# A change to a kernel

A Trainium2 kernel in raw Bass. Each change is traced through the code before it is run; then its result is given, and at the end why.

## The kernel

This version passes the check below. Parts that the changes do not touch are left out, as marked.

~~~python
from contextlib import ExitStack
import concourse.bass as bass
from concourse import mybir
F32 = mybir.dt.float32
I32 = mybir.dt.int32
BF16 = mybir.dt.bfloat16
ALU = mybir.AluOpType
ACT = mybir.ActivationFunctionType
AX = mybir.AxisListType
P = 128
NEG = -9.0e15
EPS = 1e-5
# ... lines 13 to 19 left out
SORTED = 48
TIES = 24
OPEN = 256
def scope(nc, ctx):
    def sb(name, shape, dt=F32):
        return ctx.enter_context(nc.sbuf_tensor(name, shape, dt))
    def ps(name, shape, dt=F32):
        return ctx.enter_context(nc.psum_tensor(name, shape, dt))
    def sem(name):
        return ctx.enter_context(nc.semaphore(name))
# ... lines 30 to 50 left out
def while_over(eng, flag, least, times, body):
# ... lines 52 to 54 left out
    with eng.If(eng.snap(flag) > least):
        with eng.Fori(0, side):
            with eng.If(eng.snap(flag) > least):
                with eng.Fori(0, side):
                    with eng.If(eng.snap(flag) > least):
                        with eng.Fori(0, side):
                            with eng.If(eng.snap(flag) > least):
                                body()
# ... lines 63 to 69 stand in the diff
        self.width = width
        self.scalars = sb("scalars", [P, len(self.NAMES), 2])
# ... lines 72 to 92 left out
    def one(self, name, k):
        return self.scalars[:, self.NAMES.index(name), k:k + 1]
# ... lines 95 to 101 left out
    def sort_tops(self, eng, n_seg):
        def tops(k):
            return self.cand[k][:, 0:n_seg, :].rearrange("p a b -> p (a b)")
# ... lines 105 to 117 left out
        eng.tensor_copy(self.both("whole"), self.both("total"))
    def solve_sorted(self, eng):
        both, one = self.both, self.one
        last, tau = self.sorted[:, :, SORTED - 1], self.sorted[:, :, SORTED]
        tops = [self.sorted[:, k, 0:SORTED] for k in range(2)]
# ... lines 123 to 148 left out
        both, one = self.both, self.one
# ... lines 150 to 157 left out
        step = FIRST_STEP
# ... lines 159 to 213 left out
        both = self.both
# ... lines 215 to 244 left out
        eng.tensor_scalar(both("scale"), both(strict), 2.0 ** -24, 1.0 - 2.0 ** -24, ALU.mult, ALU.add)
# ... lines 246 to 252 left out
        def one(name):
            return self.one(name, k)
# ... lines 255 to 274 left out
        step = FIRST_STEP
# ... lines 276 to 319 left out
        eng.tensor_scalar(one("scale"), one("strict"), 2.0 ** -24, 1.0 - 2.0 ** -24, ALU.mult, ALU.add)
# ... lines 321 to 349 left out
        eng.match_replace(out=self.work[:, :], in_to_replace=self.hits[:, 8 * n:8 * n + 8], in_values=src,
                          imm_value=BIG_E)
    def drop_ties(self, eng):
        eng.match_replace(out=self.work[:, ::-1], in_to_replace=self.drops[:, :], in_values=self.work[:, ::-1],
                          imm_value=-1.0)
# ... lines 355 to 358 left out
    def select(self, eng, k, e_pad, kind, flag, regs, both_ways):
        def another():
            self.another_round(eng, k, e_pad[:, 0:self.width])
            spread_flags(eng, [self.round])
            load_flag(eng, self.round, flag, regs)
        def more_ties():
# ... lines 365 to 372 left out
            load_flag(eng, self.round, flag, regs)
        def divide():
            if both_ways:
                self.find_drops(eng, k)
            self.find_ties(eng, k)
            self.mark_ties(eng, 0, e_pad)
# ... lines 379 to 385 stand in the diff
                self.mark_ties(eng, 0, e_pad)
            eng.drain()
            if both_ways:
                self.drop_ties(eng)
            with eng.If(eng.snap(flag) > 1):
# ... lines 391 to 412 left out
def layer0(nc, d, dims, H, ident):
    N, NP, T = dims
    PAIRS = T // 2
    CH = 512
    SEGS = [-(-NP // g) for g in SEG]
    NC = -(-NP // CH)
# ... lines 419 to 424 stand in the diff
        sb, ps, sem = scope(nc, ctx)
        qT = sb("qT", [DA, NP])
        kT = sb("kT", [P, NP])
        XT = sb("XT", [P, NP])
        XR = [sb(f"XR{i}", [P, T, P + 1]) for i in range(3)]
        adj = [sb(f"adj{i}", [P, NP]) for i in range(2)]
        e = [[sb(f"e{b}{k}", [P, NP + 8]) for k in range(2)] for b in range(2)]
# ... lines 432 to 439 stand in the diff
        W3T = sb("W3T", [P, DA])
# ... lines 441 to 450 stand in the diff
        accA = ps("accA", [P, P])
        xz = ps("xz", [P, 4, P])
        xt, zp = xz[:, 0:2, :], xz[:, 2:4, :]
# ... lines 454 to 456 left out
        adj_loaded = [sem(f"l0_adj_loaded{i}") for i in range(2)]
        adj_free = sem("l0_adj_free")
# ... lines 459 to 462 left out
        e_ready = sem("l0_e_ready")
        flags_ready, flagT_ready = sem("l0_flags_ready"), sem("l0_flagT_ready")
# ... lines 465 to 478 stand in the diff
        def seq(step, p, slot):
            return (p + step * PAIRS) * 2 + slot
        def over_pairs(eng, pair, tail=1):
            with eng.Fori(0, (PAIRS - tail) // 2) as pp:
                pair(pp * 2, 0, tail)
# ... lines 484 to 489 stand in the diff
            @block.sync
            def _(eng):
                eng.dma_start(XR[0][:, :, 0:P], d["x_rows"]).then_inc(loaded, 16)
                eng.dma_start(H[:, :, :], d["x_rows"]).then_inc(loaded, 16)
                eng.dma_start(XT[:, :], d["x_t"]).then_inc(loaded, 16)
                eng.dma_start(W1T[:, :], d["W1T"]).then_inc(loaded, 16)
                eng.dma_start(W2T[:, :], d["W2T"]).then_inc(loaded, 16)
# ... lines 497 to 511 stand in the diff
                eng.drain()
                eng.affine_select(out=ident[:, :], in_=ident[:, :], compare_op=ALU.not_equal, fill=1.0,
                                  base=0, pattern=[[-1, P]], channel_multiplier=1)
                eng.drain()
                eng.sem_inc(consts, 1)
                eng.wait_ge(loaded, 16 * N_LOADS)
                for step in range(2):
                    eng.wait_ge(lg_free, 2 + step * STEP_CH + PROJ)
                    def give_q(p, k):
                        eng.wait_ge(qs_free, seq(step, p, k) + 1)
# ... lines 522 to 564 stand in the diff
                eng.sem_inc(qs_free, 2)
                eng.sem_inc(wT_free, 2)
                eng.wait_ge(loaded, 16 * N_LOADS)
# ... lines 568 to 574 stand in the diff
                        eng.wait_ge(lg_free, n + 1)
                        eng.matmul(lg[n % 2][0:DA, 0:rhs.shape[1]], lhsT, rhs, start=True, stop=True)\
                           .then_inc(lg_ready, 1)
                    def logits(p, k):
                        eng.wait_ge(qs_ready, seq(step, p, k) + 1)
                        for c in range(NC):
                            n = chunk(step, p, k, c)
                            bank = chunk(step, 0, k, c) % 2
                            sl = cols(c, N)
                            eng.wait_ge(lg_free, n + 1)
                            eng.matmul(lg[bank][:, 0:sl.stop - sl.start], qs[k][:, :], kT[:, sl],
# ... lines 586 to 611 stand in the diff
                        def turn(c):
                            sl = cols(c)
                            for j in range(sl.start // P, sl.stop // P):
                                o = j * P - sl.start
                                mm = eng.transpose(tr[(k * NC + c) % 2][:, o:o + P],
                                                   e[b][k][:, j * P:(j + 1) * P], ident[:, :])
                            mm.then_inc(tr_ready, 1)
                        turn(0)
                        for c in range(NC):
# ... lines 621 to 623 left out
                            if c == 0:
                                eng.wait_ge(rowA_ready, t + 1)
                            sl = cols(c)
                            for j in range(sl.start // P, sl.stop // P):
                                o = j * P - sl.start
                                mm = eng.matmul(accA[:, :], wT[(k * NC + c) % 2][:, o:o + P], xa[:, j, 0:P],
                                                start=(j == 0), stop=(j == T - 1))
                            if c == NC - 1:
                                mm.then_inc(accA_ready, 1)
                                eng.drain()
                                eng.sem_inc(wT_free, 1)
# ... lines 635 to 667 stand in the diff
                        eng.wait_ge(lg_free, 2 + step * STEP_CH + c + 1)
                        project(1, W2T[:, :], h1[:, cols(c)], c)
                    for c in range(NC):
                        project(2, W3T[:, :], XT[:, cols(c)], c)
                    eng.wait_ge(lg_free, 2 + step * STEP_CH + PROJ)
                    for p in range(2):
                        logits(p, 0)
# ... lines 675 to 686 stand in the diff
                        eng.wait_ge(lg_ready, n + 1)
                        sl = cols(c)
                        eng.activation(dst[:, sl], lg[n % 2][0:DA, 0:sl.stop - sl.start], ACT.Copy)\
                           .then_inc(lg_free, 1)
                    def copy_logits(p, b, k):
                        for c in range(NC):
                            sl = cols(c, N)
                            eng.wait_ge(lg_ready, chunk(step, p, k, c) + 1)
                            eng.activation(e[b][k][:, sl], lg[chunk(step, 0, k, c) % 2][:, 0:sl.stop - sl.start],
                                           ACT.Copy).then_inc(lg_free, 1)
                    def exps(p, b, k):
                        eng.wait_ge(negmax_ready, seq(step, p, k) + 1)
                        eng.activation(e[b][k][:, 0:N], e[b][k][:, 0:N], ACT.Exp, bias=negmax[k],
                                       accum_out=total[k])
                    def exp_tops(p):
                        eng.wait_ge(tops_ready, turn_of(step, p) + 1)
                        for k in range(2):
                            tops = (find.sorted[:, k, :] if step == 0 else
                                    find.cand[k][:, 0:SEGS[1], :].rearrange("p a b -> p (a b)"))
# ... lines 706 to 717 stand in the diff
                            sl = cols(c)
                            n = t * NC + c
                            eng.wait_ge(tr_ready, n + 1)
                            eng.wait_ge(wT_free, n + 1)
                            eng.activation(wT[(k * NC + c) % 2][:, 0:sl.stop - sl.start],
# ... lines 723 to 759 stand in the diff
                            project(which, dst, c)
                    for k in range(2):
                        copy_logits(0, 0, k)
                    for k in range(2):
                        exps(0, 0, k)
# ... lines 765 to 771 stand in the diff
                kinds = [eng.alloc_register(f"tile_flag{k}") for k in range(2)]
# ... lines 773 to 776 left out
                find.set_constants(eng)
# ... lines 778 to 780 left out
                eng.sem_inc(zeroed, 1)
                for step in range(2):
                    def tops(p, b, k):
                        eng.wait_ge(lg_free, 2 + chunk(step, p, k, NC - 1) + 1)
                        eng.memset(gate[:, :], 0.0)
                        segment_tops(eng, e[b][k][:, 0:N], N, find.cand[k], SEG[step])
                        eng.drain()
                        eng.tensor_reduce(rowmax[k], find.cand[k][:, 0:SEGS[step], 0], AX.X, ALU.max)
                        eng.drain()
                        eng.tensor_scalar(negmax[k], rowmax[k], -1.0, None, ALU.mult).then_inc(negmax_ready, 1)
                    def give_tops():
# ... lines 792 to 794 left out
                        eng.sem_inc(tops_ready, 1)
                    def search(p):
                        eng.wait_ge(e_ready, turn_of(step, p) + 1)
                        eng.memset(gate[:, :], 0.0)
                        if step == 0:
                            find.solve_sorted(eng)
                        else:
                            find.solve_halving(eng, SEGS[1])
                        eng.sem_inc(flags_ready, 1)
                    def read_flags(p):
                        eng.wait_ge(flagT_ready, turn_of(step, p) + 1)
                        eng.tensor_reduce(find.flag_int[:, :], flagT[:, :, :], AX.X, ALU.max)
                        eng.drain()
                        for k in range(2):
                            eng.reg_load(kinds[k], find.flag_int[0:1, k:k + 1])
# ... lines 810 to 850 stand in the diff
    eng.tensor_reduce(stat[:, :], x[:, :, :], AX.X, ALU.add)
# ... lines 852 to 860 left out
    eng.tensor_scalar(stat[:, :], stat[:, :], 1.0 / P, EPS, ALU.mult, ALU.add).then_inc(var_ready, 1)
# ... lines 862 to 870 left out
def normalize(nc, d, dims, H):
    N, NP, T = dims
    with ExitStack() as ctx:
        sb, ps, sem = scope(nc, ctx)
# ... lines 875 to 903 left out
def graph_sums(nc, d, dims, H, ident, diag, epm, negs):
    N, NP, T = dims
    HEADS = 3
    BUFS = 4
    with ExitStack() as ctx:
        sb, ps, sem = scope(nc, ctx)
# ... lines 910 to 912 left out
        adj = [sb(f"g_adj{i}", [P, NP]) for i in range(BUFS)]
# ... lines 914 to 917 left out
        WT = sb("gat_WT_s", [P, HEADS, P])
        av = sb("gat_a_s", [P, HEADS, 2])
        V = sb("V", [P, 3, HEADS])
# ... lines 921 to 933 left out
        adj_loaded = [sem(f"g_adj_loaded{i}") for i in range(BUFS)]
        adj_free = sem("g_adj_free")
# ... lines 936 to 943 left out
        NC = -(-T // 4)
# ... lines 945 to 950 left out
        with nc.Block() as block:
            @block.sync
            def _(eng):
                eng.dma_start(WT[:, :, :], d["gat_WT"]).then_inc(loaded, 16)
                eng.dma_start(av[:, :, :], d["gat_a"]).then_inc(loaded, 16)
                def load(r, q):
                    t = r * BUFS + q
                    eng.wait_ge(adj_free, t + 1)
                    eng.dma_start(adj[q][:, :], d["adjT"][bass.ds(t * P, P), :]).then_inc(adj_loaded[q], 16)
# ... lines 960 to 964 left out
            def _(eng):
                eng.sem_inc(adj_free, BUFS)
                eng.sem_inc(mask_free, 2)
                for c in range(NC):
                    if c >= 2:
                        eng.wait_ge(hT_ready, c - 1)
                    for j in range(4 * c, min(4 * c + 4, T)):
                        mm = eng.transpose(tp[c % 2][:, (j % 4) * P:(j % 4 + 1) * P], H[:, j, :], ident[:, :])
                    mm.then_inc(hT_turned, 1)
                eng.wait_ge(loaded, 32)
                for h in range(HEADS):
                    mm = eng.matmul(vp[:, h, :], WT[:, h, :], av[:, h, :], start=True, stop=True)
                mm.then_inc(v_summed, 1)
                eng.wait_ge(hT_ready, NC)
                eng.wait_ge(v_ready, 1)
                for j in range(T):
                    mm = eng.matmul(yp[:, j, :], hT[:, j * P:(j + 1) * P], V[:, :, :].rearrange("p a b -> p (a b)"),
                                    start=True, stop=True)
                mm.then_inc(y_summed, 1)
                eng.wait_ge(y_ready, 1)
                eng.wait_ge(ones_ready, 1)
                def tile(r, q):
# ... lines 987 to 989 left out
                    for j in range(T):
                        mm = eng.matmul(sp[k], H[:, j, :], adj[q][:, j * P:(j + 1) * P],
                                        start=(j == 0), stop=(j == T - 1))
                    mm.then_inc(adj_free, 1)
# ... lines 994 to 1001 left out
                    eng.sem_inc(sums_ready, 1)
                    eng.sem_inc(mask_free, 1)
                over_tiles(eng, tile)
            @block.scalar
            def _(eng):
                eng.sem_inc(sums_copied, 2)
                for c in range(NC):
                    n = min(512, NP - c * 512)
                    eng.wait_ge(hT_turned, c + 1)
                    eng.activation(hT[:, c * 512:c * 512 + n], tp[c % 2][:, 0:n], ACT.Copy).then_inc(hT_ready, 1)
                def copy_sums(r, q):
# ... lines 1013 to 1018 left out
                    eng.sem_inc(sums_copied, 1)
                over_tiles(eng, copy_sums)
            @block.vector
            def _(eng):
                eng.memset(ones[:, :], 1.0).then_inc(ones_ready, 1)
                eng.wait_ge(v_summed, 1)
                for part in range(3):
                    mm = eng.tensor_copy(V[:, part, :], vp[:, :, part % 2])
                mm.then_inc(v_ready, 1)
# ... lines 1028 to 1061 left out
def attention(nc, d, dims, H, ident, epm, negs):
    N, NP, T = dims
    HEADS = 3
    PAIRS = T // 2
    NC = -(-NP // 512)
    PER_PAIR = 2 * HEADS * NC
    BANKS = 6
    RING = 6
    LEAD = BANKS - 1
    order = [(k, h) for k in range(2) for h in range(HEADS)]
    with ExitStack() as ctx:
        sb, ps, sem = scope(nc, ctx)
        EB = sb("EB", [P, 2 * HEADS, NP])
        adj = [sb(f"a_adj{i}", [P, NP]) for i in range(2)]
        adjT = sb("a_adjT", [P, NP])
# ... lines 1077 to 1079 left out
        W = sb("gat_W_s", [P, HEADS, P])
# ... lines 1081 to 1083 left out
        negmax = [sb(f"a_negmax{i}", [P, 1]) for i in range(HEADS)]
        den = [sb(f"a_den{i}", [P, 1]) for i in range(HEADS)]
        inv = [sb(f"a_inv{i}", [P, 1]) for i in range(HEADS)]
        rows = sb("a_rows", [P, P])
# ... lines 1088 to 1096 left out
        adj_loaded = [sem(f"a_adj_loaded{i}") for i in range(2)]
# ... lines 1098 to 1102 left out
        inv_ready = sem("a_inv_ready")
# ... lines 1104 to 1118 left out
        def seq(p, n):
            return p * 2 * HEADS + n
        def chunk(p, g):
            return p * PER_PAIR + g
        def over_pairs(eng, pair):
            pair(0, True, False)
            with eng.Fori(1, PAIRS - 1) as p:
                pair(p, False, False)
            pair(PAIRS - 1, False, True)
# ... lines 1128 to 1194 left out
                def turn_rows(p, n):
                    q = seq(p, n)
                    eng.wait_ge(rows_ready, q + 1)
                    if order[n][1] == 0:
                        eng.wait_ge(sup_copied, p * 2 + order[n][0])
                    eng.wait_ge(rowsT_ready, q)
                    eng.transpose(rt, rows[:, :], ident[:, :]).then_inc(rt_ready, 1)
# ... lines 1202 to 1211 left out
                def pair(p, first, last):
                    for g in range(PER_PAIR):
                        n, c = g // NC, g % NC
                        if g + LEAD < PER_PAIR or not last:
                            turn(p, g + LEAD, first and g + LEAD < PER_PAIR, c == 0 and not (first and g == 0))
                        before = None if first and n == 0 else (p, n - 1) if n else (p - 1, len(order) - 1)
                        if before is not None and c == 3:
                            turn_rows(*before)
                        if before is not None and c == NC - 1:
                            project(*before)
                        eng.wait_ge(pT_ready, chunk(p, g) + 1)
                        if c == 0 and before is not None:
                            eng.wait_ge(rows_ready, seq(p, n))
                        for j in blocks(c):
                            mm = eng.matmul(acc[:, :], pT[g % RING][:, (j % 4) * P:(j % 4 + 1) * P],
                                            H[:, j, :], start=(j == 0), stop=(j == T - 1))
                        mm.then_inc(acc_ready if c == NC - 1 else pT_free, 1)
# ... lines 1229 to 1249 left out
                def copy_rows(p, n):
                    eng.wait_ge(acc_ready, seq(p, n) + 1)
                    eng.wait_ge(inv_ready, seq(p, n) + 1)
                    eng.activation(rows[:, :], acc[:, :], ACT.Copy, scale=inv[order[n][1]][:, :])\
                       .then_inc(rows_ready, 1)
# ... lines 1255 to 1267 left out
                def pair(p, first, last):
                    for n in range(len(order)):
                        before = None if first and n == 0 else (p, n - 1) if n else (p - 1, len(order) - 1)
                        if before is not None:
                            copy_rows(*before)
                        if n + 2 < len(order) or not last:
                            exp(p, n + 2)
                        if before is not None:
                            copy_turned(*before)
# ... lines 1277 to 1347 left out
                def pair(p, first, last):
                    for n in range(len(order)):
                        if n + 2 < len(order) or not last:
                            logits(p, n + 2, first and n == 0)
                        inverse(p, n)
                        weigh(p, n, first)
# ... lines 1354 to 1356 left out
def gates_and_output(nc, d, dims, H, ident, diag):
    N, NP, T = dims
    PAIRS = T // 2
    G = 4
    with ExitStack() as ctx:
        sb, ps, sem = scope(nc, ctx)
# ... lines 1363 to 1397 left out
        with nc.Block() as block:
# ... lines 1399 to 1430 left out
            def _(eng):
                eng.wait_ge(loaded, 16 * 12)
                eng.wait_ge(ones_ready, 1)
                def sums(p, b):
# ... lines 1435 to 1438 left out
                    RZ, NN = slice(0, 2 * P), slice(2 * P, 3 * P)
# ... lines 1440 to 1508 left out
def program(nc, d, dims):
    N, NP, T = dims
    with ExitStack() as ctx:
        sb, ps, sem = scope(nc, ctx)
        H = sb("H", [P, T, P])
        ident = sb("ident", [P, P])
# ... lines 1515 to 1522 left out
def kernel(x, adj, L0_gnn_W1, L0_gnn_W2, L0_gnn_W3, L0_gnn_U1, L0_gnn_U2, L0_gnn_ln_g, L0_gnn_ln_b,
# ... lines 1524 to 1529 left out
    N, D = x.shape
    T = -(-N // P)
    T += T % 2
    NP = T * P
    rows = np.concatenate([x] + [x[-1:]] * (NP - N), axis=0)
# ... lines 1535 to 1561 left out
~~~

## The check

Each version is built for the chip and then run in the instruction-level simulator with its race detector on. The run must end, and the outputs must be finite and agree with the reference within bounds. A version can fail by a data race, a semaphore race, a deadlock, NaN or inf, wrong values, a read of memory that it has not written, or a refusal by the build. The simulator fills memory that was never written with NaN and refuses most reads of bytes that still belong to an earlier tile.

## Change 1, to the kernel above

~~~diff
--- before.py
+++ after.py
@@ -63,7 +63,7 @@
 class Search:
     NAMES = ("total", "whole", "theta", "value", "tau", "lo", "cut", "cut_eff", "cut_kept", "above", "best", "left",
              "over", "up", "known", "reaches", "covers", "partial", "short", "strict", "backward", "cut_dropped", "scale", "levels", "shut", "mass_hi", "rowmax",
-             "negmax", "inv_sum", "inv_kept0", "inv_kept1", "kept",
+             "negmax", "inv_kept0", "inv_kept1", "kept",
              "r_above0", "r_theta", "r_below", "r_was", "r_stays", "r_moves", "r_tau", "r_hi", "r_value", "r_bound",
              "r_above", "r_known", "r_up", "r_mass")
     def __init__(self, sb, width):
@@ -379,7 +379,9 @@
             eng.reg_mov(flag, kind)
             with eng.If(eng.snap(kind) > OPEN - 1):
                 eng.drain()
-                another()
+                with eng.Fori(0, 2):
+                    with eng.If(eng.snap(flag) > OPEN - 1):
+                        another()
                 while_over(eng, flag, OPEN - 1, self.width // 8, another)
                 eng.drain()
                 self.find_ties(eng, k)
@@ -419,6 +421,8 @@
     DA = d["W2T"].shape[0]
     PROJ = 3 * NC
     STEP_CH = PROJ + T * NC
+    UNITS = 2 * PAIRS
+    TURN = PAIRS // 2
     def cols(c, end=NP):
         return slice(c * CH, min((c + 1) * CH, end))
     with ExitStack() as ctx:
@@ -432,8 +436,8 @@
         wT = [sb(f"wT{i}", [P, CH]) for i in range(2)]
         find = Search(sb, NP)
         h1 = find.work[0:DA, 0:NP]
-        rowmax, negmax, inv_sum, total, kept = (
-            [find.one(n, k) for k in range(2)] for n in ("rowmax", "negmax", "inv_sum", "total", "kept"))
+        rowmax, negmax, total, kept = (
+            [find.one(n, k) for k in range(2)] for n in ("rowmax", "negmax", "total", "kept"))
         inv_kept = [[find.one(f"inv_kept{b}", k) for k in range(2)] for b in range(2)]
         W1T = sb("W1T", [P, DA])
         W2T = sb("W2T", [DA, DA])
@@ -441,10 +445,11 @@
         UT = sb("UT", [P, 2, 2, P])
         qs = [sb(f"qs{i}", [P, P]) for i in range(2)]
         gate = sb("gate", [P, 1])
-        rawR = [sb(f"rawR{i}", [P, P + 1]) for i in range(2)]
-        rowR = [sb(f"rowR{i}", [P, P]) for i in range(2)]
-        rowA = [sb(f"rowA{i}", [P, P]) for i in range(2)]
-        xTR, xTA, zs = sb("xTR", [P, 2, P]), sb("xTA", [P, 2, P]), sb("zs", [P, 2, P])
+        inv_sums = sb("inv_sums", [P, T])
+        rawR = [[sb(f"rawR{s}{k}", [P, P + 1]) for k in range(2)] for s in range(2)]
+        rowA = [sb(f"rowA{k}", [P, P]) for k in range(2)]
+        xT = sb("xT", [P, 2, P])
+        zsR, zsA = sb("zsR", [P, 2, P]), sb("zsA", [P, 2, P])
         lg = [ps(f"lg{i}", [P, CH]) for i in range(2)]
         tr = [ps(f"tr{i}", [P, CH]) for i in range(2)]
         accR = ps("accR", [P, P + 1])
@@ -465,14 +470,16 @@
         w_ready = sem("l0_w_ready")
         tr_ready = sem("l0_tr_ready")
         wT_ready, wT_free = sem("l0_wT_ready"), sem("l0_wT_free")
-        accR_ready, rawR_ready = sem("l0_accR_ready"), sem("l0_rawR_ready")
-        sum_ready, inv_ready = sem("l0_sum_ready"), sem("l0_inv_ready")
-        rowR_ready = sem("l0_rowR_ready")
-        xtR_ready, xTR_ready = sem("l0_xtR_ready"), sem("l0_xTR_ready")
         accA_ready, rowA_ready = sem("l0_accA_ready"), sem("l0_rowA_ready")
         xtA_ready, xTA_ready = sem("l0_xtA_ready"), sem("l0_xTA_ready")
-        z_ready, zs_ready = sem("l0_z_ready"), sem("l0_zs_ready")
-        added = sem("l0_added")
+        zA_ready, zsA_ready = sem("l0_zA_ready"), sem("l0_zsA_ready")
+        addedA = sem("l0_addedA")
+        accR_ready, accR_read = sem("l0_accR_ready"), sem("l0_accR_read")
+        inv_ready, rowR_ready = sem("l0_inv_ready"), sem("l0_rowR_ready")
+        hop_done = sem("l0_hop_done")
+        xtR_ready, xTR_ready = sem("l0_xtR_ready"), sem("l0_xTR_ready")
+        zR_ready, zsR_ready = sem("l0_zR_ready"), sem("l0_zsR_ready")
+        addedR = sem("l0_addedR")
         N_LOADS = 8
         def turn_of(step, p):
             return p + step * PAIRS
@@ -484,6 +491,24 @@
                 pair(pp * 2 + 1, 1, tail)
             for p in range((PAIRS - tail) // 2 * 2, PAIRS):
                 pair(p, p % 2, PAIRS - 1 - p)
+        def units_of(p, hop):
+            if hop == 0:
+                return [(p * 2 + 1, 1), (p * 2 + 2, 0)]
+            if hop == 1:
+                return [(p * 2, 0), (p * 2 + 1, 1)]
+            return [(PAIRS, 1)]
+        def over_pairs_with_rows(eng, pair):
+            with eng.Fori(0, TURN // 2) as pp:
+                pair(pp * 2, 0, 3, 0)
+                pair(pp * 2 + 1, 1, 3, 0)
+            pair(TURN, TURN % 2, 3, 2)
+            with eng.Fori(0, (PAIRS - TURN - 3) // 2) as pp:
+                pair(pp * 2 + TURN + 1, (TURN + 1) % 2, 3, 1)
+                pair(pp * 2 + TURN + 2, TURN % 2, 3, 1)
+            for p in range(TURN + 1 + (PAIRS - TURN - 3) // 2 * 2, PAIRS):
+                pair(p, p % 2, PAIRS - 1 - p, 1)
+        def hop_of(hop):
+            return 0 if hop == 0 else 1
         def chunk(step, p, slot, c):
             return step * STEP_CH + PROJ + (p * 2 + slot) * NC + c
         with nc.Block() as block:
@@ -497,15 +522,16 @@
                 eng.dma_start(W3T[:, :], d["W3T"]).then_inc(loaded, 16)
                 eng.dma_start(UT[:, 0, :, :], d["U1T"]).then_inc(loaded, 16)
                 eng.dma_start(UT[:, 1, :, :], d["U2T"]).then_inc(loaded, 16)
-                for step in range(2):
-                    with eng.Fori(0, PAIRS) as p:
+                for hop in range(2):
+                    with eng.Fori(0, PAIRS) as q:
                         for k in range(2):
-                            eng.wait_ge(adj_free, seq(step, p, k) + 1)
-                            eng.dma_start(adj[k][:, :], d["adjT"][bass.ds((p * 2 + k) * P, P), :]).then_inc(adj_loaded[k], 16)
-                eng.wait_ge(added, 2 * PAIRS + 1)
+                            eng.wait_ge(adj_free, seq(hop, q, k) + 1)
+                            eng.dma_start(adj[k][:, :], d["adjT"][bass.ds((q * 2 + k) * P, P), :]).then_inc(adj_loaded[k], 16)
+                eng.wait_ge(addedA, 2 * PAIRS)
+                eng.wait_ge(addedR, UNITS)
             @block.gpsimd
             def _(eng):
-                eng.sem_inc(added, 1)
+                eng.sem_inc(hop_done, 2)
                 eng.memset(ident[:, :], 0.0)
                 for k in range(3):
                     eng.memset(XR[k][:, :, P:P + 1], 1.0)
@@ -522,43 +548,57 @@
                         eng.tensor_copy(qs[k][0:DA, :], qT[:, bass.ds((p * 2 + k) * P, P)])
                         eng.drain()
                         eng.sem_inc(qs_ready, 1)
-                    def add_self(p, k):
-                        src = XR[0] if step == 0 else XR[2]
-                        eng.wait_ge(rawR_ready, seq(step, p, k) + 2)
-                        eng.tensor_tensor(rawR[k][:, :], rawR[k][:, :], src[:, bass.ds(p * 2 + k, 1), :]
-                                          .rearrange("p a n -> p (a n)"), ALU.add)
-                        eng.drain()
-                        eng.sem_inc(sum_ready, 1)
-                    def give_rows(p, k):
-                        eng.wait_ge(inv_ready, seq(step, p, k) + 1)
-                        eng.tensor_tensor(rowR[k][:, :], rawR[k][:, 0:P], inv_sum[k].to_broadcast([P, P]), ALU.mult)
-                        eng.drain()
-                        eng.sem_inc(rowR_ready, 1)
-                        if step == 0:
-                            eng.tensor_copy(XR[2][:, bass.ds(p * 2 + k, 1), 0:P], rowR[k][:, :].unsqueeze(1))
                     def give_attended(p):
                         if step == 0:
                             eng.wait_ge(xTA_ready, turn_of(step, p) + 1)
                             for k in range(2):
                                 eng.tensor_copy(XR[1][:, bass.ds(p * 2 + k, 1), 0:P], rowA[k][:, :].unsqueeze(1))
-                            eng.tensor_copy(XT[:, bass.ds(p * 2 * P, 2 * P)], xTA[:, :, :].rearrange("p a n -> p (a n)"))
-                        eng.wait_ge(zs_ready, turn_of(step, p) + 2)
-                        eng.tensor_tensor(H[:, bass.ds(p * 2, 2), :], H[:, bass.ds(p * 2, 2), :], zs[:, :, :], ALU.add)
-                        eng.drain()
-                        eng.sem_inc(added, 1)
+                            eng.tensor_copy(XT[:, bass.ds(p * 2 * P, 2 * P)], xT[:, :, :].rearrange("p a n -> p (a n)"))
+                        eng.wait_ge(zsA_ready, turn_of(step, p) + 1)
+                        eng.tensor_tensor(H[:, bass.ds(p * 2, 2), :], H[:, bass.ds(p * 2, 2), :], zsA[:, :, :], ALU.add)
+                        eng.drain()
+                        eng.sem_inc(addedA, 1)
+                    def scale_rows(u, s):
+                        eng.wait_ge(inv_ready, u + 1)
+                        for k in range(2):
+                            eng.tensor_tensor(rawR[s][k][:, 0:P], rawR[s][k][:, 0:P],
+                                              inv_sums[:, bass.ds(u * 2 + k, 1)].to_broadcast([P, P]), ALU.mult)
+                        eng.drain()
+                        eng.sem_inc(rowR_ready, 2)
+                        for k in range(2):
+                            eng.tensor_copy(XR[2][:, bass.ds(u * 2 + k, 1), 0:P], rawR[s][k][:, 0:P].unsqueeze(1))
+                        eng.drain()
+                        eng.sem_inc(hop_done, 1)
+                    def add_rows(u, hop):
+                        q = u - hop * PAIRS
+                        eng.wait_ge(zsR_ready, u + 1)
+                        eng.tensor_tensor(H[:, bass.ds(q * 2, 2), :], H[:, bass.ds(q * 2, 2), :], zsR[:, :, :], ALU.add)
+                        eng.drain()
+                        eng.sem_inc(addedR, 1)
                     def pair(p, b, rest):
-                        add_self(p, 0)
-                        add_self(p, 1)
                         if rest >= 2:
                             give_q(p + 2, 0)
                             give_q(p + 2, 1)
-                        give_rows(p, 0)
-                        give_rows(p, 1)
+                        give_attended(p)
+                    def pair_with_rows(p, b, rest, hop):
+                        if rest >= 2:
+                            give_q(p + 2, 0)
+                            give_q(p + 2, 1)
+                        if hop == 0:
+                            for u, s in units_of(p, hop):
+                                scale_rows(u, s)
+                        for u, s in units_of(p, hop):
+                            add_rows(u, hop_of(hop))
                         give_attended(p)
                     for p in range(2):
                         give_q(p, 0)
                         give_q(p, 1)
-                    over_pairs(eng, pair, tail=3)
+                    if step == 0:
+                        over_pairs(eng, pair, tail=3)
+                    else:
+                        scale_rows(0, 0)
+                        add_rows(0, 0)
+                        over_pairs_with_rows(eng, pair_with_rows)
             @block.tensor
             def _(eng):
                 eng.sem_inc(adj_free, 2)
@@ -568,7 +608,6 @@
                 eng.wait_ge(consts, 1)
                 eng.wait_ge(zeroed, 1)
                 for step in range(2):
-                    xf = XR[0] if step == 0 else XR[2]
                     xa = XR[0] if step == 0 else XR[1]
                     def project(which, lhsT, rhs, c):
                         n = step * STEP_CH + which * NC + c
@@ -586,26 +625,35 @@
                                        start=True, stop=True).then_inc(lg_ready, 1)
                         eng.drain()
                         eng.sem_inc(qs_free, 1)
-                    def rows(p, k):
-                        eng.wait_ge(adj_loaded[k], (p + step * PAIRS + 1) * 16)
-                        eng.wait_ge(rawR_ready, seq(step, p, k) + 1)
-                        for j in range(T):
-                            mm = eng.matmul(accR[:, :], adj[k][:, j * P:(j + 1) * P], xf[:, j, :],
-                                            start=(j == 0), stop=(j == T - 1))
-                        mm.then_inc(accR_ready, 1)
-                        eng.drain()
-                        eng.sem_inc(adj_free, 1)
+                    def rows(u, hop):
+                        xf = XR[0] if hop == 0 else XR[2]
+                        for k in range(2):
+                            eng.wait_ge(adj_loaded[k], (u + 1) * 16)
+                            eng.wait_ge(accR_read, u * 2 + k + 1)
+                            eng.matmul(accR[:, :], ident[:, :],
+                                       xf[:, bass.ds((u - hop * PAIRS) * 2 + k, 1), :].rearrange("p a n -> p (a n)"),
+                                       start=True, stop=False)
+                            for j in range(T):
+                                mm = eng.matmul(accR[:, :], adj[k][:, j * P:(j + 1) * P], xf[:, j, :],
+                                                start=False, stop=(j == T - 1))
+                            mm.then_inc(accR_ready, 1)
+                            eng.drain()
+                            eng.sem_inc(adj_free, 1)
+                    def turn_rows(u, s):
+                        eng.wait_ge(rowR_ready, u * 2 + 2)
+                        for k in range(2):
+                            mm = eng.transpose(xt[:, k, :], rawR[s][k][:, 0:P], ident[:, :])
+                        mm.then_inc(xtR_ready, 1)
+                    def update_rows(u, hop):
+                        eng.wait_ge(xTR_ready, u + 1)
+                        for k in range(2):
+                            mm = eng.matmul(zp[:, k, :], xT[:, k, :], UT[:, 0, hop, :], start=True, stop=True)
+                        mm.then_inc(zR_ready, 1)
                     def turn_flags(p):
                         eng.wait_ge(flags_ready, turn_of(step, p) + 1)
                         for k in range(2):
                             mm = eng.transpose(flagT[:, k, :], find.flags[:, k:k + 1], ident[:, :])
                         mm.then_inc(flagT_ready, 1)
-                    def turn_rows(p):
-                        eng.wait_ge(rowR_ready, seq(step, p, 1) + 1)
-                        eng.wait_ge(zs_ready, turn_of(step, p) + 1)
-                        for k in range(2):
-                            mm = eng.transpose(xt[:, k, :], rowR[k][:, :], ident[:, :])
-                        mm.then_inc(xtR_ready, 1)
                     def attend(p, b, k):
                         t = seq(step, p, k)
                         eng.wait_ge(w_ready, t + 1)
@@ -635,33 +683,48 @@
                             else:
                                 mm.then_inc(wT_free, 1)
                     def turn_attended(p):
-                        eng.wait_ge(xTR_ready, turn_of(step, p) + 1)
                         eng.wait_ge(rowA_ready, seq(step, p, 1) + 2)
                         for k in range(2):
                             mm = eng.transpose(xt[:, k, :], rowA[k][:, :], ident[:, :])
                         mm.then_inc(xtA_ready, 1)
                     def update(p):
                         eng.wait_ge(xTA_ready, turn_of(step, p) + 1)
+                        eng.wait_ge(zsA_ready, turn_of(step, p))
                         for k in range(2):
-                            eng.matmul(zp[:, k, :], xTR[:, k, :], UT[:, 0, step, :], start=True, stop=False)
-                            mm = eng.matmul(zp[:, k, :], xTA[:, k, :], UT[:, 1, step, :], start=False, stop=True)
-                        mm.then_inc(z_ready, 1)
+                            mm = eng.matmul(zp[:, k, :], xT[:, k, :], UT[:, 1, step, :], start=True, stop=True)
+                        mm.then_inc(zA_ready, 1)
                     def pair(p, b, rest):
-                        rows(p, 0)
-                        rows(p, 1)
-                        if step == 1:
-                            turn_flags(p)
                         attend(p, b, 0)
-                        if step == 0 and rest:
+                        if rest:
                             turn_flags(p + 1)
-                        turn_rows(p)
                         attend(p, b, 1)
                         if rest >= 2:
                             logits(p + 2, 0)
                             logits(p + 2, 1)
                         turn_attended(p)
                         update(p)
-                    eng.wait_ge(added, step * PAIRS + 1)
+                    def pair_with_rows(p, b, rest, hop):
+                        units = units_of(p, hop)
+                        if hop == 2:
+                            eng.wait_ge(hop_done, PAIRS + 2)
+                        for u, s in units:
+                            rows(u, hop_of(hop))
+                        turn_flags(p)
+                        attend(p, b, 0)
+                        turn_rows(*units[0])
+                        attend(p, b, 1)
+                        if rest >= 2:
+                            logits(p + 2, 0)
+                            logits(p + 2, 1)
+                        update_rows(units[0][0], hop_of(hop))
+                        for u, s in units[1:]:
+                            turn_rows(u, s)
+                            eng.wait_ge(zsR_ready, u)
+                            update_rows(u, hop_of(hop))
+                        turn_attended(p)
+                        eng.wait_ge(zsR_ready, units[-1][0] + 1)
+                        update(p)
+                    eng.wait_ge(addedA, step * PAIRS)
                     for c in range(NC):
                         project(0, W1T[:, :], XT[:, cols(c)], c)
                     for c in range(NC):
@@ -675,12 +738,18 @@
                         logits(p, 1)
                     if step == 0:
                         turn_flags(0)
-                    over_pairs(eng, pair, tail=3)
+                        over_pairs(eng, pair, tail=3)
+                    else:
+                        rows(0, 0)
+                        turn_rows(0, 0)
+                        update_rows(0, 0)
+                        eng.wait_ge(zsR_ready, 1)
+                        over_pairs_with_rows(eng, pair_with_rows)
             @block.scalar
             def _(eng):
                 eng.sem_inc(lg_free, 2)
-                for copied in (rawR_ready, zs_ready, rowA_ready):
-                    eng.sem_inc(copied, 1)
+                eng.sem_inc(rowA_ready, 1)
+                eng.sem_inc(accR_read, 1)
                 for step in range(2):
                     def project(which, dst, c):
                         n = step * STEP_CH + which * NC + c
@@ -706,12 +775,27 @@
                             eng.activation(tops, tops, ACT.Exp, bias=negmax[k])
                         eng.drain()
                         eng.sem_inc(e_ready, 1)
-                    def copy_rows(p, k):
-                        eng.wait_ge(accR_ready, seq(step, p, k) + 1)
-                        eng.activation(rawR[k][:, :], accR[:, :], ACT.Copy).then_inc(rawR_ready, 1)
-                    def copy_turned_rows(p):
-                        eng.wait_ge(xtR_ready, turn_of(step, p) + 1)
-                        eng.activation(xTR[:, :, :], xt, ACT.Copy).then_inc(xTR_ready, 1)
+                    def copy_rows(u, s, hop):
+                        if hop == 0:
+                            eng.wait_ge(hop_done, u + 1)
+                        for k in range(2):
+                            eng.wait_ge(accR_ready, u * 2 + k + 1)
+                            if hop == 0:
+                                eng.activation(rawR[s][k][:, :], accR[:, :], ACT.Copy).then_inc(accR_read, 1)
+                            else:
+                                eng.activation(rawR[s][k][:, 0:P], accR[:, 0:P], ACT.Copy,
+                                               scale=inv_sums[:, bass.ds((u - PAIRS) * 2 + k, 1)])\
+                                   .then_inc(accR_read, 1)
+                        if hop:
+                            eng.drain()
+                            eng.sem_inc(rowR_ready, 2)
+                    def copy_turned_rows(u):
+                        eng.wait_ge(xtR_ready, u + 1)
+                        eng.activation(xT[:, :, :], xt, ACT.Copy).then_inc(xTR_ready, 1)
+                    def copy_update_rows(u):
+                        eng.wait_ge(zR_ready, u + 1)
+                        eng.wait_ge(addedR, u)
+                        eng.activation(zsR[:, :, :], zp, ACT.Copy).then_inc(zsR_ready, 1)
                     def copy_attended(p, b, k):
                         t = seq(step, p, k)
                         for c in range(NC):
@@ -723,37 +807,48 @@
                                            tr[(k * NC + c) % 2][:, 0:sl.stop - sl.start],
                                            ACT.Copy).then_inc(wT_ready, 1)
                         if k == 0:
-                            eng.wait_ge(added, turn_of(step, p) + 1)
+                            eng.wait_ge(addedA, turn_of(step, p))
                         eng.wait_ge(accA_ready, t + 1)
                         eng.activation(rowA[k][:, :], accA[:, :], ACT.Copy, scale=inv_kept[b][k])\
                            .then_inc(rowA_ready, 1)
+                    def copy_turned_attended(p):
+                        eng.wait_ge(xtA_ready, turn_of(step, p) + 1)
+                        eng.activation(xT[:, :, :], xt, ACT.Copy).then_inc(xTA_ready, 1)
                     def copy_update(p):
-                        eng.wait_ge(xtA_ready, turn_of(step, p) + 1)
-                        eng.activation(xTA[:, :, :], xt, ACT.Copy).then_inc(xTA_ready, 1)
-                        eng.wait_ge(z_ready, turn_of(step, p) + 1)
-                        eng.activation(zs[:, :, :], zp, ACT.Copy).then_inc(zs_ready, 1)
+                        eng.wait_ge(zA_ready, turn_of(step, p) + 1)
+                        eng.activation(zsA[:, :, :], zp, ACT.Copy).then_inc(zsA_ready, 1)
                     def pair(p, b, rest):
-                        if step == 0:
-                            if rest:
-                                exps(p + 1, 1 - b, 0)
-                            copy_rows(p, 0)
-                            if rest:
-                                exps(p + 1, 1 - b, 1)
-                                exp_tops(p + 1)
-                            copy_rows(p, 1)
-                        else:
-                            copy_rows(p, 0)
-                            copy_rows(p, 1)
-                            if rest:
-                                exps(p + 1, 1 - b, 0)
-                                exps(p + 1, 1 - b, 1)
-                                exp_tops(p + 1)
+                        if rest:
+                            exps(p + 1, 1 - b, 0)
                         copy_attended(p, b, 0)
-                        copy_turned_rows(p)
+                        if rest:
+                            exps(p + 1, 1 - b, 1)
+                            exp_tops(p + 1)
                         copy_attended(p, b, 1)
                         if rest >= 2:
                             copy_logits(p + 2, b, 0)
                             copy_logits(p + 2, b, 1)
+                        copy_turned_attended(p)
+                        copy_update(p)
+                    def pair_with_rows(p, b, rest, hop):
+                        units = units_of(p, hop)
+                        for u, s in units:
+                            copy_rows(u, s, hop_of(hop))
+                        if rest:
+                            exps(p + 1, 1 - b, 0)
+                            exps(p + 1, 1 - b, 1)
+                            exp_tops(p + 1)
+                        copy_attended(p, b, 0)
+                        copy_turned_rows(units[0][0])
+                        copy_attended(p, b, 1)
+                        if rest >= 2:
+                            copy_logits(p + 2, b, 0)
+                            copy_logits(p + 2, b, 1)
+                        copy_update_rows(units[0][0])
+                        for u, s in units[1:]:
+                            copy_turned_rows(u)
+                            copy_update_rows(u)
+                        copy_turned_attended(p)
                         copy_update(p)
                     for which, dst in enumerate((h1, qT, kT[0:DA, :])):
                         for c in range(NC):
@@ -765,7 +860,13 @@
                     exp_tops(0)
                     for k in range(2):
                         copy_logits(1, 1, k)
-                    over_pairs(eng, pair, tail=3)
+                    if step == 0:
+                        over_pairs(eng, pair, tail=3)
+                    else:
+                        copy_rows(0, 0, 0)
+                        copy_turned_rows(0)
+                        copy_update_rows(0)
+                        over_pairs_with_rows(eng, pair_with_rows)
             @block.vector
             def _(eng):
                 flag = eng.alloc_register("round_flag")
@@ -810,41 +911,41 @@
                     def select(p, b, k):
                         find.select(eng, k, e[b][k][:, :], kinds[k], flag, regs, step == 1)
                         eng.reciprocal(inv_kept[b][k], kept[k]).then_inc(w_ready, 1)
-                    def invert_sums(p):
+                    def invert_sums(u, s):
                         for k in range(2):
-                            eng.wait_ge(sum_ready, seq(step, p, k) + 1)
-                            eng.reciprocal(inv_sum[k], rawR[k][:, P:P + 1]).then_inc(inv_ready, 1)
-                    if step == 0:
-                        def whole(p, b, before):
-                            tops(p, b, 0)
-                            tops(p, b, 1)
+                            eng.wait_ge(accR_read, u * 2 + k + 2)
+                            inv = eng.reciprocal(inv_sums[:, bass.ds(u * 2 + k, 1)], rawR[s][k][:, P:P + 1])
+                        inv.then_inc(inv_ready, 1)
+                    def pair(p, b, rest):
+                        search(p)
+                        if rest:
+                            tops(p + 1, 1 - b, 0)
+                        read_flags(p)
+                        select(p, b, 0)
+                        select(p, b, 1)
+                        if rest:
+                            tops(p + 1, 1 - b, 1)
                             give_tops()
-                            if before is not None:
-                                invert_sums(before)
-                            search(p)
-                            read_flags(p)
-                            select(p, b, 0)
-                            select(p, b, 1)
-                        whole(0, 0, None)
-                        with eng.Fori(0, (PAIRS - 1) // 2) as pp:
-                            whole(pp * 2 + 1, 1, pp * 2)
-                            whole(pp * 2 + 2, 0, pp * 2 + 1)
-                        invert_sums(PAIRS - 1)
-                        continue
-                    def pair(p, b, rest):
+                    def pair_with_rows(p, b, rest, hop):
                         search(p)
                         if rest:
                             tops(p + 1, 1 - b, 0)
                             tops(p + 1, 1 - b, 1)
                             give_tops()
                         read_flags(p)
+                        if hop == 0:
+                            for u, s in units_of(p, hop):
+                                invert_sums(u, s)
                         select(p, b, 0)
-                        invert_sums(p)
                         select(p, b, 1)
                     tops(0, 0, 0)
                     tops(0, 0, 1)
                     give_tops()
-                    over_pairs(eng, pair)
+                    if step == 0:
+                        over_pairs(eng, pair)
+                    else:
+                        invert_sums(0, 0)
+                        over_pairs_with_rows(eng, pair_with_rows)
 def layernorm_rows(eng, x, sq, stat, rstd, std_ready, var_ready, turn, T):
     def spread(v):
         return v[:, :].unsqueeze(2).to_broadcast([P, T, P])
~~~

### Trace

1. Hunks in order.
- `NAMES` loses `inv_sum`.
- `select` replaces one `another()` with two guarded trips.
- `UNITS` and `TURN` appear.
- SBUF: `inv_sums`, four `rawR`, one `xT`, `zsR` and `zsA`; `rowR`, `xTR`, `xTA` and `zs` go.
- Semaphores are split into A and R families, plus `accR_read` and `hop_done`.
- `units_of` and `over_pairs_with_rows` schedule residual rows as units inside step 1.
- Sync loads `adj` by hop.
- GpSimd gains `scale_rows` and `add_rows`; `add_self` becomes an identity matmul.
- TensorE gains `rows(u, hop)`, `turn_rows`, `update_rows` and a new pair order.
- ScalarE gains the matching copies.
- VectorE interleaves step 0 by pair and writes `inv_sums`.

2. Do the units cover both hops? The old step 0 runs `whole(0)` and then `(PAIRS - 1) // 2` doubled trips, so PAIRS is odd. PAIRS 9 serves as the example, with TURN 4. The preamble does unit 0; pairs 0..3 do units 1,2 up to 7,8; pair 4 does unit 9; pairs 5..8 do 10,11 up to 16,17. That is 18 units, equal to `UNITS`. An odd TURN would skip a pair (PAIRS 11: pairs 0..3, then 5). N is not printed, so that stays open and is not guessed at.

3. Is the SBUF growth a concern? Removed: 1032+1024+1024+3072 = 6152 bytes per partition. Added: 4T+2064+1024+1024+2048 = 6160+4T. The growth is small, about 100 bytes.

4. Does `adj` flow? Sync waits for `seq(hop, q, k) + 1`; `adj_free` starts at 2 and each `rows` half adds 1. `rows` waits for `(u + 1) * 16`. Unit 0 needs 16, unit 9 needs 160, unit 17 needs 288, and each buffer gets 18 loads. The counts agree.

5. Is accR safe? `accR_read` starts at 1, and `rows` waits for `u * 2 + k + 1`: unit 0 half 0 needs 1, half 1 needs 2 after the first copy. The identity matmul has `start=True` and the others `start=False`, one group at a time. `invert_sums` waits for `u * 2 + k + 2`, which is 2 and 3 for unit 0, exactly its own two copies. Both hold.

6. Can a `rawR` slot be overwritten early? Unit 2 reuses slot 0 and waits for `hop_done` 3; it starts at 2, so `scale_rows(0)` has finished with its XR[2] copy. The transpose of unit 0 is covered because ScalarE's `copy_turned_rows(0)` waited for `xtR_ready` earlier. For hop 1, TensorE's `eng.wait_ge(hop_done, PAIRS + 2)` needs all nine scalings, which also orders XR[2] and `inv_sums`. No overwrite found.

7. Does a cycle of waits exist in step 1? For pair 0, TensorE does rows 1 and 2, and ScalarE copies them needing `hop_done` 2 and 3, both available after the preamble. VectorE searches, takes tops of pair 1, reads flags, inverts and selects. GpSimd scales 1 and 2 before adding. ScalarE's `copy_update_rows(1)` needs `addedR` 1, from the preamble add; unit 2 needs 2, from `add_rows(1)`. The middle pair runs only unit 9, after all nine scalings. At the end sync waits for `addedA` 18 and `addedR` 18. In step 0, `exp_tops(p+1)` follows `copy_attended(p, 0)`, and TensorE issues `attend(p, b, 0)` before `turn_flags(p+1)`. It flows.

8. What about `xT`, now shared? `copy_turned_rows(2)` overwrites it after ScalarE waited for `zR_ready` 2 in `copy_update_rows(1)`, so `update_rows(1)` has read it. The GpSimd read in step 0 precedes `addedA`, which ScalarE awaits before the next row copy. `zsR` is guarded by `eng.wait_ge(addedR, u)`. The bytes are covered.

9. What about the bank under `xt` and `zp`? `xz = ps("xz", [P, 4, P])` is 4 × 128 × 4 = 2048 bytes, and `xt, zp = xz[:, 0:2, :], xz[:, 2:4, :]`. The Trainium skill, in its PSUM page, gives a bank as 2 KiB per partition, and says a TensorE write together with a ScalarE read in one bank and quadrant is a collision even at disjoint columns. Thus every write of `xt` must be ordered against every read of `zp`. The old `turn_rows` waited for `zs_ready` before its transpose, so that order existed.

10. Step 0 first: `turn_attended(p)` has no `zsA_ready` wait ahead of it. Its `rowA_ready` wait follows a ScalarE copy that waited for `addedA` p, which GpSimd raised after `zsA_ready` p. So `copy_update(p-1)` precedes the transpose. This one is ordered. The first unit in step 1 is too: in hop 0, `rowR_ready` comes from GpSimd after `give_attended(p-1)`; in hop 1 from ScalarE after a drain.

11. Second unit in pair 0 of step 1: TensorE runs `update_rows(1, 0)`, whose last matmul raises `zR_ready` to 2. Next in its queue is `turn_rows(2, 0)`, and only after that `eng.wait_ge(zsR_ready, u)`. `turn_rows` waits for `rowR_ready` 6 alone, raised by `scale_rows(2)`, which depends on `inv_ready` 3 and on no `zsR`. GpSimd scales both units before `add_rows(1)`. So that wait may already be met while ScalarE runs `eng.activation(zsR[:, :, :], zp, ACT.Copy)` for unit 1. TensorE then writes `xt` with all 128 partitions in the bank ScalarE is reading. No semaphore lies between the two; the `zsR_ready` wait comes one call too late and guards only the write of `zp`.

12. The same occurs at the end of the pair: after `update_rows(2, 0)`, `turn_attended(p)` waits for `rowA_ready`, whose ScalarE copy precedes `copy_update_rows`; `zsR_ready` is awaited only after the transpose. Pair 4 has this second form too, and hop 1 pairs have both.

13. Remaining places. `inv_sums[:, bass.ds(...)]` as a ScalarE `scale` is a pointer operand at a register offset; the Trainium skill does not say this is refused. The two guarded trips in `select` keep the first because `flag` equals `kind`. Step 0's `tops(p+1)` before `select(p)` overwrites `cand[0]` and the slot-0 maxima; any readers inside `select` are left out.

14. Weighing: the counts terminate and the bytes are ordered, but ScalarE's read of `zp` and TensorE's write of `xt` in the same bank are unordered in every `pair_with_rows`. The order is missing on every schedule, although overlap depends on timing. An odd TURN would be a later, shape-dependent fault. The forecast is a data race of the PSUM bank kind, met first at pair 0 of step 1.

Verdict before the run: it fails with a data race (chance of passing: 30 in 100).

### Result

The version failed with a data race.

~~~text
PsumBankConflict: PSUM bank conflict (core 0): Activation READ(xz) and the earlier PE WRITE(xz) both use PSUM bank 6, partitions 0-31, and nothing orders them: the earlier instruction is PE instruction #1974 and engine Activation is only synchronized with PE instructions through #1972.
Prior Instruction I-2556 :  PE Matmult out=[dt.float32@xz_set+128:[[512, 128], [1, 128]]] in=[dt.float32@ident_set:[[128, 128], [1, 128]], dt.float32@rawR01_set:[[129, 128], [1, 128]]] start_tensor_calc=True stop_tensor_calc=True is_transpose=True tile_size=(128, 128) tile_position=(0, 0)  update:S[l0_xtR_ready]++1
Current Instruction I-5708 : ACT Activation wait:S[l0_addedR]>=R[Activation_tmp_5507] out=[dt.float32@zsR_set:[[256, 128], [1, 256]]] in=[dt.float32@xz_set+256:[[512, 128], [1, 256]], 0, 1, 0] func=ActivationFunctionType.Copy  update:S[l0_zsR_ready]++1
~~~

## Trying a fix

Step 11 found it: PE #1974 is the second transpose of `turn_rows(2, 0)`, from `rawR01`; I-5708 is the `zp` read of `copy_update_rows(1)`, synchronized only through #1972, the last matmul of `update_rows(1, 0)`. Step 12 names the same slip before `turn_attended(p)`.

~~~diff
--- before.py
+++ after.py
@@ -719,9 +719,9 @@
                         update_rows(units[0][0], hop_of(hop))
                         for u, s in units[1:]:
+                            eng.wait_ge(zsR_ready, u)
                             turn_rows(u, s)
-                            eng.wait_ge(zsR_ready, u)
                             update_rows(u, hop_of(hop))
+                        eng.wait_ge(zsR_ready, units[-1][0] + 1)
                         turn_attended(p)
-                        eng.wait_ge(zsR_ready, units[-1][0] + 1)
                         update(p)
                     eng.wait_ge(addedA, step * PAIRS)
~~~

Each wait now stands before the transpose that writes `xt`, so ScalarE has finished reading `zp`. No count changes. ScalarE reaches `copy_update_rows` without needing the delayed transpose, and GpSimd scales both units before its first `add_rows`, so no cycle of waits arises. The remaining risk is a fault hidden behind this one, in left-out lines of `select` or in the loop bounds for an unprinted N. Chance of passing: 82 in 100.

The patched version passed the check.

The pass confirms that the two moved waits clear the reported conflict; the patched version was not run on a chip. It cures the fault and gives up only the overlap of those transposes with ScalarE's copies. "PE #1974 is the second transpose of `turn_rows(2, 0)`" is right in slot and half, but the message prints no unit. The second move was never run alone.

## Why change 1 failed

`xz` is one bank: 4 × 128 × 4 = 2048 bytes. The rule is the Trainium skill's, on its PSUM page: two engines in one bank and quadrant collide even at disjoint columns. A chip would be harmed whenever the two overlap in time: the page gives `PSUM_COLLISION`, status 1004, with mostly wrong data for the colliding read. Before the change, `turn_rows` waited for `zs_ready` first.

The trace in hindsight. The forecast was right, and step 11 decided it. Step 12's second fault is real by the code: `turn_attended(p)` ran before `eng.wait_ge(zsR_ready, units[-1][0] + 1)`.

Step 3's "Removed: 1032+1024+1024+3072 = 6152" counts `rowA`, which stays, on both sides; without it, removed is 5128 and added 5136+4T. It also leaves out that `NAMES` loses `inv_sum`, two floats or 8 bytes of `scalars`, so by the printed shapes the growth is 4T, not 8+4T. Its "about 100 bytes" guesses T, which is not printed.

The patched version keeps the `inv_sums` scale operand, the TURN schedule and step 0's early `tops`, and it passed, so none of the doubts of steps 2 and 13 is a fault at the checked shape. With PAIRS 11 the schedule would still skip pair 4.

To carry over. When parts of one PSUM bank serve as separate buffers and a change splits or reorders the work, check that accesses by two different engines to the same bank and quadrant are ordered, directly or through a chain of waits, even where they touch different bytes.
